# A change to a kernel

A Trainium2 kernel in raw Bass. Each change is traced through the code before it is run; then its result is given, and at the end why.

## The inputs

From the reference program:

~~~python
kernel_name = 'mk_conv_preact_d2_conv_nchw512_r4_cc65c7'
~~~

The reference program's inputs, by name, type and shape:

~~~text
x: float32 [32, 128, 16, 16]
L0_conv_grid1: float32 [128, 12]
L0_conv_base_w1: float32 [16, 128]
L0_conv_spline_w1: float32 [16, 128, 8]
L0_conv_scaler1: float32 [16, 128]
L0_conv_grid2: float32 [16, 12]
L0_conv_base_w2: float32 [128, 16]
L0_conv_spline_w2: float32 [128, 16, 8]
L0_conv_scaler2: float32 [128, 16]
L1_conv_w_pw1: float32 [256, 128]
L1_conv_w_pw2: float32 [128, 256]
L1_conv_star_scale: float32 [1]
L1_conv_star_bias: float32 [1]
L1_conv_rw_fc1_w: float32 [64, 128, 1, 1]
L1_conv_rw_fc1_b: float32 [64]
L1_conv_rw_conv_w: float32 [64, 64, 1, 1]
L1_conv_rw_conv_b: float32 [64]
L1_conv_rw_fc2_w: float32 [1024, 64, 1, 1]
L1_conv_rw_fc2_b: float32 [1024]
L1_conv_sp_fc1_w: float32 [64, 128, 3, 3]
L1_conv_sp_fc1_b: float32 [64]
L1_conv_sp_fc2_w: float32 [1024, 64, 3, 3]
L1_conv_sp_fc2_b: float32 [1024]
L1_conv_complex_weights: float32 [16, 9, 4, 2]
L1_conv_spatial_weights: float32 [16, 16, 4]
~~~

## The kernel

This version passes the check below. Parts that the changes do not touch are left out, as marked.

~~~python
from contextlib import ExitStack
import numpy as np
import concourse.bass as bass
from concourse import mybir
F32 = mybir.dt.float32
F16 = mybir.dt.float16
BF16 = mybir.dt.bfloat16
I32 = mybir.dt.int32
ALU = mybir.AluOpType
ACT = mybir.ActivationFunctionType
AX = mybir.AxisListType.X
P = 128
NB = 32
C = 128
SIDE = 16
HW = SIDE * SIDE
MED = 2 * C
NF = 4
HID = 64
TAPS = 9
KH = 16
KNOTS = 12
ORDER = 3
NK = KNOTS - 1 - ORDER
GROUP = 4
EPS = 1e-5
FMAX = 3.4028235e38
IT = 4
NIT = NB // IT
PAIRS = 5
GROUPS = 6
LEFT_PART = [0, 0, 0, 1, 1, 2]
RIGHT_PART = [0, 1, 2, 0, 1, 0]
BLOCK = 32
LOOP = 7
X_CHUNKS = 8
HALF = NB // 2
NPAIR = HALF // 2
def pair_tap(p):
    return min(2 * p, TAPS - 2)
def slots():
    inner = range(1, SIDE // 2)
    half = SIDE // 2
    found = [((0, 0), (0, half)), ((half, 0), (half, half))]
    for first in (0, 1):
        for ky in range(first, SIDE, 2):
            found += [((ky, kx), (ky, kx)) for kx in inner]
        for ky in range(first, half, 2):
            if ky:
                found += [((ky, kx), (ky, kx)) for kx in (0, half)]
    assert len(found) == P
    return found
def constants():
    half = SIDE // 2
    fs = half + 1
    ident = np.eye(P)
    group = np.kron(np.eye(P // GROUP), np.full((GROUP, GROUP), 1.0 / GROUP))
    h, w = np.divmod(np.arange(HW), SIDE)
    forward = np.zeros((P, 2, 2, 64))
    inverse = np.zeros((2, 64, 2, P))
    sym = np.zeros((SIDE, fs, 2, 2, P))
    for n, (fa, fb) in enumerate(slots()):
        odd, col = divmod(n, 64)
        real = fa != fb
        for part, (ky, kx) in enumerate((fa, fb)):
            angle = 2 * np.pi * (ky * h + kx * w) / SIDE
            wave = np.cos(angle) if real or part == 0 else -np.sin(angle)
            forward[:, odd, part, col] = wave[:P] / SIDE
            inverse[part, col, odd] = wave[:P] * (1 if real else 2) / SIDE
            re_im = 0 if real else part
            if real or kx not in (0, half):
                sym[ky, kx, re_im, part, n] = 1
            else:
                sym[ky, kx, re_im, part, n] = 0.5
                sym[(SIDE - ky) % SIDE, kx, re_im, part, n] = 0.5 if re_im == 0 else -0.5
    sym = sym.reshape(2, SIDE * fs // 2, 2, 2 * P).transpose(1, 0, 2, 3).reshape(SIDE * fs // 2, -1)
    return {
        "ident": ident, "group": group, "apart": ident - group, "forward": forward.reshape(P, -1),
        "inverse": inverse.reshape(P, -1), "sym": sym,
    }
class Steps:
    def __init__(self, eng, sem):
        self.eng, self.sem, self.base, self.n = eng, sem, 0, 0
    def did(self, ins):
        ins.then_inc(self.sem, 1)
        self.n += 1
    def settle(self):
        self.eng.wait_ge(self.sem, self.base + self.n)
    def then(self, ins):
        self.did(ins)
        self.settle()
    def enter(self, start, i, per):
        self.base, self.n = start + i * per, 0
    def leave(self, start, rounds, per):
        assert self.n == per, self.n
        self.base, self.n = start + rounds * per, 0
EARLY = {"ident": P, "group": P, "apart": P, "grid1": KNOTS, "spline1": NK * KH, "base1": KH, "scaler1": KH}
KAN2 = {"grid2": KNOTS, "spline2": NK * C, "base2": C, "scaler2": C}
LATER = {"conv": TAPS * HID, "rw1": HID, "pw1": MED, "rwc": P, "pw2": MED, "logit_bias": 32, "hidden_bias": 3,
         "star": 2, "forward": 4 * 64, "inverse": 2 * P, "pixel_filters": 2 * NF}
SYM = {"sym": 4 * 2 * P, "filters": 2 * 2 * NF}
def columns(pack, name):
    lo = sum(list(pack.values())[:list(pack).index(name)])
    return slice(lo, lo + pack[name])
def build(nc, x, early, kan2, later, sym, branch_r, branch_s, out):
    ctx = ExitStack()
    with ctx:
        def sb(name, shape, dt=F32):
            return ctx.enter_context(nc.sbuf_tensor(name, shape, dt))
        def ps(name, shape, dt=F32):
            return ctx.enter_context(nc.psum_tensor(name, shape, dt))
        def sem(name):
            return ctx.enter_context(nc.semaphore(name))
# ... lines 114 to 119 left out
        def of(tensor, pack, name):
            return tensor[:, columns(pack, name)]
# ... lines 122 to 126 left out
        rwc_t = of(later_sb, LATER, "rwc")
# ... lines 128 to 172 left out
        r1 = sb("r1", [P, 512])
        s_all = sb("s_all", [P, NIT, 2, SIDE, SIDE])
        r2 = sb("r2", [P, 2, HW], BF16)
        r2_sum = sb("r2_sum", [P, NIT, 2])
# ... lines 177 to 200 left out
        bank = [ps(f"bank{n}", [P, 512])[:, :] for n in range(8)]
# ... lines 202 to 220 left out
        rw1_done, conv_done, rwc_done = sem("rw1_done"), sem("conv_done"), sem("rwc_done")
        r1_ready, s1_ready, r2_ready = sem("r1_ready"), sem("s1_ready"), sem("r2_ready")
        sums_ready, logits_done, copied, turned, soft_in, soft_exp = (sem(n) for n in (
            "sums_ready", "logits_done", "copied", "turned", "soft_in", "soft_exp"))
# ... lines 225 to 227 left out
        dft_done, xt_done, w_done, spec_ready, sw_ready = (sem(n) for n in (
            "dft_done", "xt_done", "w_done", "spec_ready", "sw_ready"))
        terms_ready, prod_ready, qt_ready, y_done, y_ready = (sem(n) for n in (
            "terms_ready", "prod_ready", "qt_ready", "y_done", "y_ready"))
        sp_done, sp_added, folded_done, folded_ready, waves_ready, fin_ready, stored = (sem(n) for n in (
            "sp_done", "sp_added", "folded_done", "folded_ready", "waves_ready", "fin_ready", "stored"))
        def one(ap, n):
            if isinstance(n, int):
                return ap[:, n]
            return ap[:, bass.ds(n, 1)].squeeze(1)
        def half_of(half):
            return slice(half * HALF, (half + 1) * HALF)
        def pixels(t):
            return t.rearrange("p k (h w) -> p k h w", w=SIDE)
        def of_part(half, part, last):
            rows = rt_cols[:, half].rearrange("p m (q g f) b -> p (m q) g (f b)", q=4, f=NF)
            first = LEFT_PART.index(part)
            return rows[:, :, first, :] if last is None else rows[:, :, first + 1:last + 1, :]
# ... lines 246 to 251 left out
            def load(n):
                sp.dma_start(x_all[:, n * k:(n + 1) * k, :],
                             x[n * k:(n + 1) * k].rearrange("b c h w -> c b (h w)")).then_inc(in_x[n], 16)
# ... lines 255 to 281 left out
            def places(half, layer):
                n = (C, KH)[layer]
                images = half_of(half)
                pool.wait_ge(inv_ready, 2)
                pool.wait_ge(dist_ready[half], layer + 1)
                for k in range(1, ORDER + 1):
                    m = KNOTS - k
                    pool.tensor_tensor(k_rel[0:n, k - 1, 0:m, images], k_dist[0:n, 0:m, images],
                                       k_inv[0:n, layer, k - 1, 0:m].unsqueeze(2).broadcast_to([n, m, HALF]), ALU.mult).then_inc(rel_ready[half], 1)
# ... lines 291 to 312 left out
            def products(i):
                pool.wait_ge(terms_ready, 3 * i + 3)
                if not isinstance(i, int) or i >= 1:
                    pool.wait_ge(y_done, i)
                halved = [t[:, :, :, :].rearrange("p m a (o s) -> p m a o s", o=2) for t in (t_re, t_im)]
                pool.tensor_tensor(prod[:, :, :, 0, :], halved[0][:, :, 0], halved[1][:, :, 1], ALU.subtract).then_inc(prod_ready, 1)
                pool.tensor_tensor(prod[:, :, :, 1, :], halved[0][:, :, 1], halved[1][:, :, 0], ALU.add).then_inc(prod_ready, 1)
            def unfold(i):
                pool.wait_ge(folded_ready, 2 * i + 2)
                if not isinstance(i, int) or i >= 1:
                    pool.wait_ge(fin_ready, i)
                pool.tensor_tensor(waves[:, 0, :], folded[:, 0, :], folded[:, 1, :], ALU.add).then_inc(waves_ready, 1)
                pool.tensor_tensor(waves[:, 1, :], folded[:, 0, :], folded[:, 1, :], ALU.subtract).then_inc(waves_ready, 1)
                pool.wait_ge(waves_ready, 2 * i + 2)
                pool.wait_ge(sp_added, i + 1)
                pool.tensor_tensor(one(x_all, i), one(x_all, i), waves[:, :, :].rearrange("p u s -> p (u s)"), ALU.add).then_inc(fin_ready, 1)
# ... lines 329 to 336 left out
        def _(act):
            act.dma_start(kan2_sb[:, :], kan2).then_inc(in_kan2, 16)
            tables = Steps(act, tables_set)
            def ahead(function):
                tables.settle()
                tables.did(act.activation(scratch[:, :], eps[:, 0:1], function))
            act.wait_ge(const_set, 1)
            ahead(ACT.Sqrt)
            def deviation(half, n):
                act.wait_ge(const_set, 1)
                act.wait_ge(var_ready[half], n)
                act.activation(small[:, 0, half_of(half)], gm_var[half], ACT.Sqrt, bias=eps[:, 0:1]).then_inc(std_ready[half], 1)
            def sigmoid_sum(half, layer):
                n, sums = ((KH, kan_hid), (C, kan_out))[layer]
                act.wait_ge(kan_done[half], layer + 1)
                act.activation(k_in[0:n, 1, half_of(half)], sums[half][0:n, :], ACT.Sigmoid).then_inc(kan_sig[half], 1)
            def sigmoid_in(half, layer):
                n = (C, KH)[layer]
                act.wait_ge(kan_in[half], layer + 1)
                act.activation(k_in[0:n, 1, half_of(half)], k_in[0:n, 0, half_of(half)], ACT.Sigmoid).then_inc(kan_sig[half], 1)
# ... lines 357 to 370 left out
            def z_high(it, images=range(IT)):
                for k in images:
                    b = it * IT + k
                    act.activation(z_all[:, b, 0, :], x_all[:, b, :], ACT.Identity,
                                   bias=coef[:, 3, b:b + 1], scale=coef[:, 2, b:b + 1]).then_inc(zh_ready[it], 1)
            def route_hidden(it):
                act.wait_ge(rw1_done, it + 1)
                if it >= 1:
                    act.wait_ge(rwc_done, it)
                act.activation(r1[:, :], bank[2 + it % 2], ACT.Relu, bias=bias_col[:, 1:2], scale=w_max[:, 1:2]).then_inc(r1_ready, 1)
            def conv_hidden(it):
                act.wait_ge(conv_done, it + 1)
                for j in range(2):
                    act.activation(s_all[:, it, j].rearrange("p h w -> p (h w)"), bank[it % 2][:, j * HW:(j + 1) * HW], ACT.Relu,
                                   bias=bias_col[:, 0:1], scale=w_max[:, 0:1], accum_out=win[:, 1, 1, it, j:j + 1]).then_inc(s1_ready, 1)
            def second_hidden(it):
                act.wait_ge(rwc_done, it + 1)
                if it >= 1:
                    act.wait_ge(r2_ready, 2 * it)
                for j in range(2):
                    act.activation(r2[:, j, :], bank[5 + it % 2][:, j * HW:(j + 1) * HW], ACT.Relu,
                                   bias=bias_col[:, 2:3], accum_out=r2_sum[:, it, j:j + 1]).then_inc(r2_ready, 1)
            act.wait_ge(coef_ready[0], 1)
            z_high(0, (0, 1))
            z_high(1)
            z_high(2)
            route_hidden(0)
            z_high(3)
            deviation(1, 1)
            conv_hidden(0)
            act.wait_ge(filt_done, 2)
            act.activation(filters[:, :], bank[4].bitcast(BF16)[:, 0:512], ACT.Identity).then_inc(filt_ready, 1)
            second_hidden(0)
            sigmoid_in(1, 0)
            route_hidden(1)
            conv_hidden(1)
            second_hidden(1)
            sigmoid_sum(1, 0)
            sigmoid_in(1, 1)
            route_hidden(2)
            conv_hidden(2)
            second_hidden(2)
            sigmoid_sum(1, 1)
            ahead(ACT.Sqrt)
# ... lines 415 to 419 left out
            conv_hidden(3)
            second_hidden(3)
            z_high(5)
            route_hidden(4)
            conv_hidden(4)
            second_hidden(4)
            def logits_copy(half):
                act.wait_ge(logits_done, half + 1)
                if half:
                    act.wait_ge(turned, 1)
                act.activation(by_image[:, :, :].rearrange("p s m -> p (s m)"), bank[7 - 7 * half], ACT.Identity).then_inc(copied, 1)
            def exponentials(half):
                act.wait_ge(soft_in, half + 1)
                act.activation(logit, logit, ACT.Exp).then_inc(soft_exp, 1)
            def repeated_part(half, part):
                act.wait_ge(rt_ready, 3 * half + part + 1)
                copies = of_part(half, part, (2, 4)[part])
                act.activation(copies, of_part(half, part, None).unsqueeze(2).broadcast_to(list(copies.shape)), ACT.Identity).then_inc(rt_dup, 1)
            def relu_square(i):
                act.wait_ge(v_done, i + 1)
                if not isinstance(i, int) or i >= 1:
                    act.wait_ge(sq_ready, i)
                act.activation(relu_v[:, :], bank[0], ACT.Relu, scale=w_max[:, 2:3]).then_inc(relu_ready, 1)
                act.wait_ge(relu_ready, i + 1)
                if not isinstance(i, int) or i >= 1:
                    act.wait_ge(xp_ready, i)
                act.activation(sq_v[:, :], relu_v[:, :], ACT.Square).then_inc(sq_ready, 1)
            def spectrum(i):
                act.wait_ge(dft_done, i + 1)
                if not isinstance(i, int) or i >= 1:
                    act.wait_ge(terms_ready, 3 * i)
                act.activation(spec[:, :, :, :].rearrange("p m a s -> p (m a s)"), bank[2], ACT.Identity).then_inc(spec_ready, 1)
            def spatial_mix(i):
                act.wait_ge(w_done, i + 1)
                if not isinstance(i, int) or i >= 1:
                    act.wait_ge(qt_ready, i)
                act.activation(swt[:, :, :], mixed_pixel, ACT.Identity).then_inc(sw_ready, 1)
            def route_copy(n):
                act.wait_ge(rt_done, n + 1)
                if not isinstance(n, int) or n >= 1:
                    act.wait_ge(w_done, 2 * n)
                act.activation(route[:, :, :], bank[7][:, 0:2 * P].rearrange("p (m c) -> p m c", m=2), ACT.Identity).then_inc(rt_out, 1)
            def y_copy(i):
                act.wait_ge(y_done, i + 1)
                if not isinstance(i, int) or i >= 1:
                    act.wait_ge(folded_done, i)
                act.activation(y_sb[:, :, :].rearrange("p a d -> p (a d)"), bank[1][:, 0:2 * C], ACT.Identity).then_inc(y_ready, 1)
            def folded_copy(i):
                act.wait_ge(folded_done, i + 1)
                if not isinstance(i, int) or i >= 1:
                    act.wait_ge(waves_ready, 2 * i)
                act.activation(folded[:, 0, :], bank[7][:, 2 * P:3 * P], ACT.Identity,
                               bias=one(coef[:, 1, :].unsqueeze(2), i)).then_inc(folded_ready, 1)
                act.activation(folded[:, 1, :], bank[7][:, 3 * P:], ACT.Identity).then_inc(folded_ready, 1)
            logits_copy(0)
            z_high(6)
            exponentials(0)
            route_hidden(5)
            conv_hidden(5)
            second_hidden(5)
            z_high(7)
            repeated_part(0, 0)
            repeated_part(0, 1)
            route_hidden(6)
            conv_hidden(6)
            second_hidden(6)
            relu_square(0)
            route_copy(0)
            route_hidden(7)
            spectrum(0)
            relu_square(1)
            conv_hidden(7)
            spatial_mix(0)
            second_hidden(7)
            def round_of(i, pair, j, between=None):
                relu_square(i + 2)
                spectrum(i + 1)
                spatial_mix(i + 1)
                if j == 0:
                    route_copy(pair + 1)
                if between:
                    between()
                y_copy(i)
                folded_copy(i)
            round_of(0, 0, 0)
            round_of(1, 0, 1)
            round_of(2, 1, 0)
            round_of(3, 1, 1, lambda: logits_copy(1))
            round_of(4, 2, 0)
            round_of(5, 2, 1)
            exponentials(1)
            round_of(6, 3, 0)
# ... lines 512 to 530 left out
        def _(dve):
# ... lines 532 to 540 left out
            def inverses(layer, n, grid):
                for k in range(1, ORDER + 1):
                    steps.did(tt(k_den[0:n, layer, k - 1, 0:KNOTS - k], grid[:, k:KNOTS], grid[:, 0:KNOTS - k], ALU.subtract))
                steps.settle()
                for k in range(1, ORDER + 1):
                    last = dve.reciprocal(k_inv[0:n, layer, k - 1, 0:KNOTS - k], k_den[0:n, layer, k - 1, 0:KNOTS - k])
                    if k < ORDER:
                        steps.did(last)
                last.then_inc(inv_ready, 1)
# ... lines 550 to 552 left out
            def statistics(start, stop):
                k = NB // X_CHUNKS
                for b in range(start, stop):
                    if b % k == 0:
                        dve.wait_ge(in_x[b // k], 16)
                    dve.bn_stats(stats[:, b, :], x_all[:, b, :]).then_inc(stats_in[b // HALF], 1)
# ... lines 559 to 573 left out
            def group_spread(half, n):
                images = half_of(half)
                dve.wait_ge(gm_out[half], n)
                steps.did(dve.tensor_scalar(t6[:, images], gm_dev[half], (0.5, 1.0)[n - 1], None, ALU.mult))
                if n == 1:
                    steps.did(dve.tensor_scalar(g_mean[:, images], gm_mean[half], 0.5, None, ALU.mult))
                else:
                    steps.did(tt(g_mean[:, images], coef[:, 1, images], gm_mean[half], ALU.subtract))
                steps.settle()
                steps.then(tt(t4[:, images], t6[:, images], t6[:, images], ALU.mult))
                tt(t5[:, images], t4[:, images], var[:, images], ALU.add).then_inc(gm_in[half], 1)
            def inverse_deviation(half, n):
                images = half_of(half)
                dve.wait_ge(std_ready[half], n)
                steps.then(dve.reciprocal(small[:, 7, images], small[:, 0, images]))
            def kan_input(half):
                images = half_of(half)
                inverse_deviation(half, 1)
                steps.then(tt(t1[:, images], t6[:, images], small[:, 7, images], ALU.mult))
                steps.did(tt(nan_mask[:, images], t1[:, images], t1[:, images], ALU.is_equal))
                steps.then(dve.tensor_scalar(t2[:, images], t1[:, images], FMAX, -FMAX, ALU.min, ALU.max))
                dve.copy_predicated(k_in[:, 0, images], nan_mask[:, images], t2[:, images]).then_inc(kan_in[half], 1)
                dve.wait_ge(kan_in[half], 1)
# ... lines 597 to 618 left out
            def kan_hidden(half):
                images = half_of(half)
                dve.wait_ge(kan_sig[half], 2)
                tt(k_in[0:KH, 0, images], kan_hid[half][0:KH, :], k_in[0:KH, 1, images], ALU.mult).then_inc(kan_in[half], 1)
                dve.wait_ge(kan_in[half], 2)
            def image_coefficients(half):
                ca, cb = (coef[:, n, half_of(half)] for n in range(2))
                images = half_of(half)
                dve.wait_ge(kan_sig[half], 4)
                steps.then(tt(t1[:, images], k_in[:, 1, images], small[:, 7, images], ALU.mult))
                steps.did(tt(t2[:, images], t6[:, images], t1[:, images], ALU.mult))
                steps.then(dve.tensor_scalar(ca, t1[:, images], 1.0, None, ALU.add))
                tt(mean[:, images], t2[:, images], mean[:, images], ALU.add).then_inc(gm_in[half], 1)
                steps.did(dve.scalar_tensor_tensor(out=cb, in0=g_mean[:, images], scalar=-1.0, in1=t1[:, images], op0=ALU.mult, op1=ALU.mult))
                steps.then(tt(t3[:, images], ca, ca, ALU.mult))
                steps.did(tt(var[:, images], t3[:, images], var[:, images], ALU.mult))
                steps.settle()
            def z_coefficients(half):
                images = half_of(half)
                ca, cb, cza, czb = (coef[:, n, images] for n in range(4))
                inverse_deviation(half, 2)
                steps.did(tt(cza, ca, small[:, 7, images], ALU.mult))
                tt(czb, g_mean[:, images], small[:, 7, images], ALU.mult).then_inc(coef_ready[half], 1)
                dve.wait_ge(coef_ready[half], 1)
                steps.settle()
# ... lines 644 to 647 left out
            for n, span in enumerate(spans):
                dve.tensor_reduce(maxima[:, n:n + 1], later_sb[:, span], AX, ALU.max, apply_absolute_value=True).then_inc(max_cols, 1)
            kan_input(0)
            kan_layer(0, 0)
            dve.wait_ge(max_rows, 1)
            steps.then(dve.tensor_reduce(maxima_t[:, 0:1], bank[0][0:3, 128:256], AX, ALU.max))
            dve.tensor_scalar(maxima_d[:, :], ident[0:3, 0:3], maxima_t[:, 0:1], None, ALU.mult).then_inc(max_diag, 1)
            kan_hidden(0)
            dve.wait_ge(max_done, 1)
# ... lines 657 to 665 left out
            def z_high(it, images):
                for k in images:
                    b = it * IT + k
                    dve.tensor_scalar(z_all[:, b, 0, :], x_all[:, b, :], coef[:, 2, b:b + 1], coef[:, 3, b:b + 1],
                                      ALU.mult, ALU.add).then_inc(zh_ready[it], 1)
            def z_low(it):
                for k in range(IT):
                    b = it * IT + k
                    steps.did(dve.tensor_scalar(z32[:, k, :], x_all[:, b, :], coef[:, 2, b:b + 1], coef[:, 3, b:b + 1], ALU.mult, ALU.add))
                steps.settle()
                dve.wait_ge(zh_ready[it], IT)
                images = slice(it * IT, (it + 1) * IT)
                tt(z_all[:, images, 1, :], z32[:, :, :], z_all[:, images, 0, :], ALU.subtract).then_inc(zl_ready, 1)
            def edges(lo, hi):
                dve.wait_ge(s1_ready, 2 * hi)
                flat = s_all[:, lo:hi].rearrange("p n j h w -> p (n j) h w")
                r, c = (t[:, lo:hi].rearrange("p n j e -> p (n j) e") for t in (rows, cols_sum))
                steps.did(dve.tensor_reduce(r, flat[:, :, 0:SIDE:SIDE - 1, :], AX, ALU.add))
                steps.did(dve.tensor_reduce(c, flat[:, :, :, 0:SIDE:SIDE - 1].rearrange("p n h e -> p n e h"), AX, ALU.add))
                steps.did(dve.tensor_copy(corners[:, lo:hi].rearrange("p n j a e -> p (n j) a e"),
                                          flat[:, :, 0:SIDE:SIDE - 1, 0:SIDE:SIDE - 1]))
            def windows(half):
                its = slice(half * NIT // 2, (half + 1) * NIT // 2)
                steps.settle()
                sums = win[:, :, :, its, :]
                bar = bars[:, :, :, its, :]
                total = sums[:, 1, 1]
                r, c = rows[:, its], cols_sum[:, its]
                for k, e in ((0, 1), (2, 0)):
                    steps.did(tt(sums[:, 1, k], total, c[:, :, :, e], ALU.subtract))
                    steps.did(tt(sums[:, k, 1], total, r[:, :, :, e], ALU.subtract))
                    for ex in range(2):
                        steps.did(tt(bar[:, e, ex], r[:, :, :, e], corners[:, its, :, e, ex], ALU.subtract))
                steps.settle()
                for k, e in ((0, 1), (2, 0)):
# ... lines 701 to 723 left out
            windows(0)
            def image_sums(half):
                dve.wait_ge(zeroed, 4)
                if half:
                    dve.wait_ge(logits_done, 1)
                dve.wait_ge(win_done, half + 1)
                steps.settle()
                its = slice(half * NIT // 2, (half + 1) * NIT // 2)
                dve.wait_ge(r2_ready, 2 * its.stop)
                win_b = win_p[:, :, :].rearrange("p q (n g j) -> p q n g j", g=2, j=2)[:, :, its]
                taps = win[:, :, :, :, :].rearrange("p a b n j -> p (a b) n j")[:, :, its]
                r2_b = r2_p[:, :].rearrange("p (n g j) -> p n g j", g=2, j=2)[:, its]
                for g in range(2):
                    rows_g = slice(HID * g, HID * g + HID)
                    for u in range(2):
                        rows_u = slice(HID * u, HID * u + HID)
                        dve.tensor_scalar(win_b[rows_u, 0:4, :, g, :], taps[rows_g, u:8:2], 1.0 / HW, None, ALU.mult).then_inc(sums_ready, 1)
                    dve.tensor_scalar(win_b[HID:P, 4, :, g, :], taps[rows_g, 8], 1.0 / HW, None, ALU.mult).then_inc(sums_ready, 1)
                    dve.tensor_scalar(r2_b[:, :, g, :], r2_sum[rows_g, its, :], 1.0 / HW, None, ALU.mult).then_inc(sums_ready, 1)
            by_filter = logit.rearrange("p (q f) b -> p q f b", f=NF)
            over = [P, 8, NF, NPAIR]
            sm = rt_max[:, 0]
            def logits(half):
                dve.wait_ge(turned, half + 1)
                tt(logit, bank[7 - 7 * half][:, 0:16 * HALF].rearrange("p (t b) -> p t b", b=NPAIR),
                   bias_t.unsqueeze(2).broadcast_to([P, 32, NPAIR]), ALU.add).then_inc(logits_read, 1)
            def centred(half):
                dve.wait_ge(logits_read, half + 1)
                steps.then(dve.tensor_reduce(sm, by_filter.rearrange("p q f b -> p q b f"), AX, ALU.max))
                tt(by_filter, by_filter, sm.unsqueeze(2).broadcast_to(over), ALU.subtract).then_inc(soft_in, 1)
            def routing(half):
                dve.wait_ge(soft_exp, half + 1)
                steps.then(dve.tensor_reduce(sm, by_filter.rearrange("p q f b -> p q b f"), AX, ALU.add))
                steps.then(dve.reciprocal(rt_max[:, 1], sm))
                steps.then(tt(by_filter, by_filter, rt_max[:, 1].unsqueeze(2).broadcast_to(over), ALU.mult))
            def routing_part(half, part):
                own = of_part(half, part, None)
                left = rt_res.rearrange("p (q f) b -> p q (f b)", f=NF)
                src = left if part else logit.rearrange("p (q f) b -> p q (f b)", f=NF)
                if part == 0:
                    dve.wait_ge(rt_zeroed, 1)
                dve.tensor_copy(own, src).then_inc(rt_ready, 1)
                if part < 2:
                    dve.wait_ge(rt_ready, 3 * half + part + 1)
                    steps.then(tt(left, src, own, ALU.subtract))
            def halves(i, p):
                dve.wait_ge(sq_ready, i + 1)
                if not isinstance(i, int) or i >= 2:
                    dve.wait_ge(xt_done, i - 1)
                dve.tensor_scalar(xp[p].rearrange("p t m -> p (t m)"), sq_v, star[:, 0:1],
                                  star[:, 1:2], ALU.mult, ALU.add).then_inc(xp_ready, 1)
                dve.wait_ge(xp_ready, i + 1)
                if not isinstance(i, int) or i >= 1:
                    dve.wait_ge(dft_done, i)
                    dve.wait_ge(eo_ready, i)
# ... lines 779 to 781 left out
            def terms(i):
                dve.wait_ge(spec_ready, i + 1)
                dve.wait_ge(w_done, i + 1)
                if not isinstance(i, int) or i >= 1:
                    dve.wait_ge(prod_ready, 2 * i)
                wide_shape = [P, 2, 2, P - 2]
                tt(t_re[:, :, :, 2:P], spec[:, :, :, 2:P], mixed_slot[:, :, 0, 2:P].unsqueeze(2).broadcast_to(wide_shape), ALU.mult).then_inc(terms_ready, 1)
                tt(t_im[:, :, :, 2:P], spec[:, :, :, 2:P], mixed_slot[:, :, 1, 2:P].unsqueeze(2).broadcast_to(wide_shape), ALU.mult).then_inc(terms_ready, 1)
                tt(t_re[:, :, :, 0:2], spec[:, :, :, 0:2], mixed_slot[:, :, :, 0:2], ALU.mult).then_inc(terms_ready, 1)
            def spatial(i):
                dve.wait_ge(sw_ready, i + 1)
                dve.wait_ge(xt_done, i + 1)
                if not isinstance(i, int) or i >= 1:
                    dve.wait_ge(sp_done, i)
                tt(qt[:, :, :], bank[5].rearrange("p (m s) -> p m s", m=2), swt[:, :, :], ALU.mult).then_inc(qt_ready, 1)
            def finish(i):
                dve.wait_ge(sp_done, i + 1)
                dve.scalar_tensor_tensor(out=one(x_all, i), in0=one(x_all, i), scalar=one(coef[:, 0, :].unsqueeze(2), i),
                                         in1=bank[6][:, 0:HW], op0=ALU.mult, op1=ALU.add).then_inc(sp_added, 1)
            image_sums(0)
            z_low(5)
# ... lines 803 to 815 left out
            def round_of(i, p):
                halves(i + 2, p)
                terms(i + 1)
                spatial(i + 1)
                finish(i)
# ... lines 821 to 862 left out
        def _(pe):
            mm = pe.matmul
            def turn(dst, src, n):
                return pe.transpose(dst, src, ident[0:n, 0:n])
            def group_means(half, n):
                pe.wait_ge(gm_in[half], 2 * n - 1)
                src = (small[:, 1, half_of(half)], mean[:, half_of(half)])[n - 1]
                for dst, w in ((gm_dev[half], apart), (gm_mean[half], group)):
                    last = mm(dst, w, src, start=True, stop=True)
                last.then_inc(gm_out[half], 1)
            def group_variances(half, n):
                pe.wait_ge(gm_in[half], 2 * n)
                mm(gm_var[half], group, small[:, 6, half_of(half)], start=True, stop=True).then_inc(var_ready[half], 1)
            def kan_sums(half, layer):
                n, w, dst, outputs = ((C, kan1_t, kan_hid[half], KH), (KH, kan2_t, kan_out[half], C))[layer]
                pe.wait_ge(kan_w_ready, 2)
                for k in range(NK + 1):
                    if k in (0, NK):
                        pe.wait_ge(kan_rhs[half], 2 * layer + 1 + k // NK)
                    for o in range(0, outputs, 32):
                        outs = slice(o, min(o + 32, outputs))
                        last = mm(dst[outs, :], w[:, k, outs], k_rhs[0:n, k, half_of(half)], start=(k == 0), stop=(k == NK))
                last.then_inc(kan_done[half], 1)
            def stir(n):
                for _ in range(n):
                    mm(bank[1][:, 0:P], group, ident, start=True, stop=True)
            pe.wait_ge(in_early, 16)
            pe.wait_ge(in_x[2], 16)
# ... lines 891 to 896 left out
            for part in range(2):
                for k in range(4):
                    u, c = divmod(k, 2)
                    last = mm(bank[5][:, part * NF:(part + 1) * NF], sym_sb[:, u, c, part * P:(part + 1) * P],
                              cw_sb[:, u, c:2 * NF:2], start=(k == 0), stop=(k == 3))
            last.then_inc(filt_done, 1)
# ... lines 903 to 907 left out
            pe.wait_ge(const_set, 3)
            mm(bank[0][:, 256:259], ones[:, :], maxima_d[:, :], start=True, stop=True).then_inc(max_done, 1)
            stir(16)
            kan_sums(0, 1)
# ... lines 912 to 920 left out
            def taps(it, n, lo=0, hi=TAPS + 1):
                u = it % 2
                w, part = passes[n]
                if n == 0 and lo == 0:
                    pe.wait_ge(zh_ready[it], IT)
                    if it >= 2:
                        pe.wait_ge(r1_ready, it - 1)
                        pe.wait_ge(s1_ready, 2 * it - 2)
                        pe.wait_ge(r2_ready, 2 * it - 2)
                if part == 1 and lo == 0:
                    pe.wait_ge(zl_ready, it + 1)
                order = [TAPS] + ([*around, centre] if n == 2 else [centre, *around])
                for t in order[lo:hi]:
                    dy, dx = (t // 3 - 1, t % 3 - 1) if t < TAPS else (0, 0)
                    rows_in, cols_in = (slice(max(d, 0), SIDE + min(d, 0)) for d in (dy, dx))
                    rows_out, cols_out = (slice(max(-d, 0), SIDE + min(-d, 0)) for d in (dy, dx))
                    for g in range(2):
                        b = it * IT + 2 * g
                        dst = pixels(bank[2 + u if t == TAPS else u][HID * g:HID * g + HID, :].rearrange("p (k s) -> p k s", k=2))
                        last = mm(dst[:, :, rows_out, cols_out], w[:, t, :], pixels(z_all[:, b:b + 2, part, :])[:, :, rows_in, cols_in],
                                  start=(n == 0 and t in (TAPS, centre)), stop=(n == 2 and t in (TAPS, centre)))
                    if n == 2 and t == TAPS:
                        last.then_inc(rw1_done, 1)
                    if n == 2 and t == centre:
                        last.then_inc(conv_done, 1)
            def second_pointwise(it):
                pe.wait_ge(r1_ready, it + 1)
                mm(bank[5 + it % 2], rwc_t, r1[:, :], start=True, stop=True).then_inc(rwc_done, 1)
            taps(0, 0)
            taps(0, 1)
            taps(0, 2, 0, 3)
            group_means(1, 1)
            taps(0, 2, 3)
            second_pointwise(0)
            pe.wait_ge(filt_cols, 2 * GROUPS)
            for n in range(4):
                last = pe.transpose(bank[4].bitcast(BF16)[:, n * P:(n + 1) * P], f_cols[:, n, :], ident_b[:, :])
            last.then_inc(filt_done, 1)
            taps(1, 0, 0, 5)
            group_variances(1, 1)
            taps(1, 0, 5)
            taps(1, 1)
            taps(1, 2)
            second_pointwise(1)
            taps(2, 0, 0, 7)
            kan_sums(1, 0)
# ... lines 967 to 983 left out
            def logits(half):
                pe.wait_ge(in_branch, 32)
                pe.wait_ge(sums_ready, 8 * (half + 1))
                for p in range(PAIRS):
                    for f in range(NF):
                        mm(bank[7 - 7 * half][NB * f:NB * f + NB, 0:MED], win_p[:, p, :], sp_t[:, p, f, :],
                           start=(p == 0), stop=(p == PAIRS - 1))
                for f in range(NF):
                    last = mm(bank[7 - 7 * half][NB * f:NB * f + NB, MED:2 * MED], r2_p[:, :], rwf_t[:, f, :], start=True, stop=True)
                last.then_inc(logits_done, 1)
            def turn_logits(half):
                pe.wait_ge(copied, half + 1)
                dst = bank[7 - 7 * half][:, 0:16 * HALF].rearrange("p (m j s f n) -> p s m j f n", j=2, s=2, f=NF, m=2)
                pick = ident.rearrange("p (f n j) -> p j f n", f=NF, j=2)[:, :, :, half * NPAIR:(half + 1) * NPAIR]
                for s in range(2):
                    for m in range(2):
                        last = mm(dst[:, s, m], by_image[:, s, m * P:(m + 1) * P], pick, start=True, stop=True)
                last.then_inc(turned, 1)
            logits(0)
            taps(5, 0)
            def expand(i):
                if not isinstance(i, int) or i >= 1:
                    pe.wait_ge(relu_ready, i)
                z = one(z_all, i)
                for t in range(2):
                    cols = slice(t * P, (t + 1) * P)
                    for n, (part, w) in enumerate(((0, pw1_h), (1, pw1_h), (0, pw1_l))):
                        last = mm(bank[0][:, t * MED:(t + 1) * MED], z[:, part, cols], w, start=(n == 0), stop=(n == 2))
                last.then_inc(v_done, 1)
            def transform(i, p):
                pe.wait_ge(eo_ready, i + 1)
                if not isinstance(i, int) or i >= 1:
                    pe.wait_ge(spec_ready, i)
                dst = bank[2].rearrange("p (m a s) -> p m a s", m=2, a=2)
                for odd in range(2):
                    for m in range(2):
                        last = mm(dst[:, m, :, 64 * odd:64 * odd + 64], eo[:, odd, m * P:(m + 1) * P], forward[:, odd, :, :],
                                  start=True, stop=True)
                last.then_inc(dft_done, 1)
                if not isinstance(i, int) or i >= 1:
                    pe.wait_ge(qt_ready, i)
                for m in range(2):
                    for t in range(2):
                        last = turn(bank[5][:, m * HW + t * P:m * HW + (t + 1) * P], xp[p][:, t, m * P:(m + 1) * P], P)
                last.then_inc(xt_done, 1)
            def mix(i, pair, j):
                pe.wait_ge(rt_out, pair + 1)
                if not isinstance(i, int) or i >= 1:
                    pe.wait_ge(terms_ready, 3 * i)
                    pe.wait_ge(sw_ready, i)
                for m in range(2):
                    for s in range(2):
                        start = BLOCK * (2 * j + s)
                        last = mm(bank[3 + s][:, m * HW:(m + 1) * HW], route[start:start + BLOCK, m, :],
                                  filters[start:start + BLOCK, (1 - s) * HW:(2 - s) * HW], start=True, stop=True)
                last.then_inc(w_done, 1)
            def turn_route(n, half):
                if isinstance(n, int) and n == 0:
                    pe.wait_ge(rt_ready, 3)
                    pe.wait_ge(rt_dup, 2)
                if not isinstance(n, int) or n >= 1:
                    pe.wait_ge(rt_out, n)
                if not isinstance(n, int) or n >= 2:
                    pe.wait_ge(folded_ready, 4 * (n - 1))
                for m in range(2):
                    last = mm(bank[7][:, m * P:(m + 1) * P], one(rt_cols[:, half, m].rearrange("p r b -> p b r"), n - half * NPAIR),
                              ident_b[:, :], start=True, stop=True)
                last.then_inc(rt_done, 1)
            def reduce(i):
                pe.wait_ge(prod_ready, 2 * i + 2)
                if not isinstance(i, int) or i >= 1:
                    pe.wait_ge(y_ready, i)
                for odd in range(2):
                    for m in range(2):
                        last = mm(bank[1][:, odd * C:(odd + 1) * C], prod[:, m, odd].rearrange("p a s -> p (a s)"), pw2_t[:, m, :],
                                  start=(m == 0), stop=(m == 1))
                last.then_inc(y_done, 1)
            def compose(i, turned_routes):
                pe.wait_ge(qt_ready, i + 1)
                if not isinstance(i, int) or i >= 1:
                    pe.wait_ge(sp_added, i)
                for m in range(2):
                    last = mm(bank[6][:, 0:HW], pw2_t[:, m, :], qt[:, m, :], start=(m == 0), stop=(m == 1))
                last.then_inc(sp_done, 1)
                pe.wait_ge(y_ready, i + 1)
                pe.wait_ge(rt_out, turned_routes)
                if not isinstance(i, int) or i >= 1:
                    pe.wait_ge(folded_ready, 2 * i)
                for odd in range(2):
                    last = mm(bank[7][:, (2 + odd) * P:(3 + odd) * P], y_sb[:, odd, :], inverse[:, odd, :], start=True, stop=True)
                last.then_inc(folded_done, 1)
            turn_logits(0)
            taps(5, 1)
            taps(5, 2)
            second_pointwise(5)
            for n in range(3):
                taps(6, n)
            second_pointwise(6)
            taps(7, 0)
            pe.wait_ge(s1_ready, 2 * (NIT - 1))
            expand(0)
            taps(7, 1)
            pe.wait_ge(logits_read, 1)
            turn_route(0, 0)
            taps(7, 2, 0, 5)
            pe.wait_ge(r1_ready, NIT - 1)
            pe.wait_ge(r2_ready, 2 * NIT - 2)
            transform(0, 0)
            expand(1)
            taps(7, 2, 5)
            second_pointwise(7)
            pe.wait_ge(filt_ready, 1)
            mix(0, 0, 0)
            def round_of(i, pair, j, half=0, between=None):
                if isinstance(i, int) and i == 0:
                    transform(1, 1)
                    expand(2)
                else:
                    if isinstance(i, int) and i == 4:
                        pe.wait_ge(copied, 2)
                    if isinstance(i, int) and i == 5:
                        pe.wait_ge(logits_read, 2)
                    expand(i + 2)
                    transform(i + 1, 1 - j)
                mix(i + 1, pair + j, 1 - j)
                if j == 0:
                    turn_route(pair + 1, half)
                if between:
                    between()
                if isinstance(i, int) and i == 0:
                    pe.wait_ge(s1_ready, 2 * NIT)
                reduce(i)
                if isinstance(i, int) and i == 0:
                    pe.wait_ge(r2_ready, 2 * NIT)
                compose(i, pair + 2)
            def logits_between():
                pe.wait_ge(relu_ready, 6)
                logits(1)
            def turn_between():
                pe.wait_ge(relu_ready, 7)
                turn_logits(1)
# ... lines 1125 to 1128 left out
            with pe.Fori(0, 4) as k:
                for n in range(4):
                    round_of(4 * k + HALF - 2 + n, 2 * k + NPAIR - 1 + n // 2, n % 2, 1)
            transform(NB - 1, 1)
            mix(NB - 1, NPAIR * 2 - 1, 1)
            reduce(NB - 2)
            compose(NB - 2, NB // 2)
            reduce(NB - 1)
            compose(NB - 1, NB // 2)
def packed(pack, rows, parts):
    assert list(parts) == list(pack)
    flat = [np.reshape(parts[name], (rows, pack[name])) for name in pack]
    return np.ascontiguousarray(np.concatenate(flat, axis=1))
def layout(inputs):
    given = {name.split("_conv_", 1)[-1]: np.asarray(a) for name, a in inputs.items()}
    con = {name: a.astype(np.float32) for name, a in constants().items()}
    twice = lambda a: np.concatenate([a, a])
    rwc = np.zeros((P, P), np.float32)
    rwc[:HID, :HID] = rwc[HID:, HID:] = given["rw_conv_w"][:, :, 0, 0].T
    early = packed(EARLY, P, {
        "ident": con["ident"], "group": con["group"], "apart": con["apart"], "grid1": given["grid1"],
        "spline1": given["spline_w1"].transpose(1, 2, 0), "base1": given["base_w1"].T, "scaler1": given["scaler1"].T,
    })
    kan2 = packed(KAN2, KH, {
        "grid2": given["grid2"], "spline2": given["spline_w2"].transpose(1, 2, 0),
        "base2": given["base_w2"].T, "scaler2": given["scaler2"].T,
    })
    later = packed(LATER, P, {
        "conv": given["sp_fc1_w"].reshape(HID, C, TAPS).transpose(1, 2, 0), "rw1": given["rw_fc1_w"][:, :, 0, 0].T,
        "pw1": given["w_pw1"].T, "rwc": rwc, "pw2": given["w_pw2"].reshape(C, 2, P).transpose(2, 1, 0),
        "logit_bias": np.concatenate([given["sp_fc2_b"], given["rw_fc2_b"]]).reshape(2, NF, 2, P)[:, :, :, None].transpose(4, 2, 3, 0, 1).repeat(2, axis=2),
        "hidden_bias": np.stack([twice(given[n]) for n in ("sp_fc1_b", "rw_fc1_b", "rw_conv_b")], axis=1),
        "star": np.broadcast_to(np.concatenate([given["star_scale"], given["star_bias"]]), (P, 2)),
        "forward": con["forward"], "inverse": con["inverse"],
        "pixel_filters": given["spatial_weights"].reshape(2, P, NF).transpose(1, 0, 2),
    })
    sym = packed(SYM, 72, {
        "sym": con["sym"], "filters": given["complex_weights"].reshape(2, 72, 2 * NF).transpose(1, 0, 2),
    })
    branch_r = given["rw_fc2_w"][:, :, 0, 0].T
    by_tap = given["sp_fc2_w"].reshape(NF * MED, HID, TAPS).transpose(2, 1, 0)
    branch_s = np.stack([by_tap[pair_tap(p):pair_tap(p) + 2].reshape(2 * HID, NF * MED) for p in range(PAIRS)], axis=1)
    return {"x": given["x"], "early": early, "kan2": kan2, "later": later, "sym": sym,
            "branch_r": np.ascontiguousarray(branch_r), "branch_s": branch_s.reshape(P, -1)}
def kernel(**inputs):
    import concourse.bacc as bacc
    from concourse.bass_utils import run_bass_kernel_spmd
    nc = bacc.Bacc("TRN2", target_bir_lowering=False, num_devices=1)
    arrays, args = {}, []
    for name, a in layout(inputs).items():
        arrays[f"in_{name}"] = a = np.ascontiguousarray(a)
        args.append(nc.dram_tensor(f"in_{name}", a.shape, mybir.dt.from_np(a.dtype), kind="ExternalInput").ap())
    args.append(nc.dram_tensor("out_0", (NB, C, SIDE, SIDE), F32, kind="ExternalOutput").ap())
    build(nc, *args)
    r = run_bass_kernel_spmd(nc, [arrays], core_ids=[0])
    return r.results[0]["out_0"]
~~~

## The check

Each version is built for the chip and then run in the instruction-level simulator with its race detector on. The run must end, and the outputs must be finite and agree with the reference within bounds. A version can fail by a data race, a semaphore race, a deadlock, NaN or inf, wrong values, a read of memory that it has not written, or a refusal by the build. The simulator fills memory that was never written with NaN and refuses most reads of bytes that still belong to an earlier tile.

## Change 1, to the kernel above

~~~diff
--- before.py
+++ after.py
@@ -388,7 +388,7 @@
                 if it >= 1:
                     act.wait_ge(r2_ready, 2 * it)
                 for j in range(2):
-                    act.activation(r2[:, j, :], bank[5 + it % 2][:, j * HW:(j + 1) * HW], ACT.Relu,
+                    act.activation(r2[:, j, :], bank[5 + j][:, 0:HW], ACT.Relu,
                                    bias=bias_col[:, 2:3], accum_out=r2_sum[:, it, j:j + 1]).then_inc(r2_ready, 1)
             act.wait_ge(coef_ready[0], 1)
             z_high(0, (0, 1))
@@ -489,8 +489,8 @@
             spectrum(0)
             relu_square(1)
             conv_hidden(7)
+            second_hidden(7)
             spatial_mix(0)
-            second_hidden(7)
             def round_of(i, pair, j, between=None):
                 relu_square(i + 2)
                 spectrum(i + 1)
@@ -739,7 +739,7 @@
                         rows_u = slice(HID * u, HID * u + HID)
                         dve.tensor_scalar(win_b[rows_u, 0:4, :, g, :], taps[rows_g, u:8:2], 1.0 / HW, None, ALU.mult).then_inc(sums_ready, 1)
                     dve.tensor_scalar(win_b[HID:P, 4, :, g, :], taps[rows_g, 8], 1.0 / HW, None, ALU.mult).then_inc(sums_ready, 1)
-                    dve.tensor_scalar(r2_b[:, :, g, :], r2_sum[rows_g, its, :], 1.0 / HW, None, ALU.mult).then_inc(sums_ready, 1)
+                    dve.tensor_scalar(r2_b[:, :, :, g], r2_sum[rows_g, its, :], 1.0 / HW, None, ALU.mult).then_inc(sums_ready, 1)
             by_filter = logit.rearrange("p (q f) b -> p q f b", f=NF)
             over = [P, 8, NF, NPAIR]
             sm = rt_max[:, 0]
@@ -945,7 +945,14 @@
                         last.then_inc(conv_done, 1)
             def second_pointwise(it):
                 pe.wait_ge(r1_ready, it + 1)
-                mm(bank[5 + it % 2], rwc_t, r1[:, :], start=True, stop=True).then_inc(rwc_done, 1)
+                if it >= 1:
+                    pe.wait_ge(r2_ready, 2 * it)
+                for g in range(2):
+                    rows_g = slice(HID * g, HID * g + HID)
+                    for k in range(2):
+                        last = mm(bank[5 + g][HID * k:HID * k + HID, 0:HW], rwc_t[rows_g, HID * k:HID * k + HID], r1[rows_g, k * HW:(k + 1) * HW],
+                                  start=True, stop=True)
+                last.then_inc(rwc_done, 1)
             taps(0, 0)
             taps(0, 1)
             taps(0, 2, 0, 3)
@@ -1010,7 +1017,7 @@
                     for n, (part, w) in enumerate(((0, pw1_h), (1, pw1_h), (0, pw1_l))):
                         last = mm(bank[0][:, t * MED:(t + 1) * MED], z[:, part, cols], w, start=(n == 0), stop=(n == 2))
                 last.then_inc(v_done, 1)
-            def transform(i, p):
+            def waves_of(i, p):
                 pe.wait_ge(eo_ready, i + 1)
                 if not isinstance(i, int) or i >= 1:
                     pe.wait_ge(spec_ready, i)
@@ -1020,12 +1027,18 @@
                         last = mm(dst[:, m, :, 64 * odd:64 * odd + 64], eo[:, odd, m * P:(m + 1) * P], forward[:, odd, :, :],
                                   start=True, stop=True)
                 last.then_inc(dft_done, 1)
-                if not isinstance(i, int) or i >= 1:
+            def turn_pixels(i, p):
+                if isinstance(i, int) and i == 0:
+                    pe.wait_ge(r2_ready, 2 * NIT)
+                else:
                     pe.wait_ge(qt_ready, i)
                 for m in range(2):
                     for t in range(2):
                         last = turn(bank[5][:, m * HW + t * P:m * HW + (t + 1) * P], xp[p][:, t, m * P:(m + 1) * P], P)
                 last.then_inc(xt_done, 1)
+            def transform(i, p):
+                waves_of(i, p)
+                turn_pixels(i, p)
             def mix(i, pair, j):
                 pe.wait_ge(rt_out, pair + 1)
                 if not isinstance(i, int) or i >= 1:
@@ -1088,7 +1101,7 @@
             taps(7, 2, 0, 5)
             pe.wait_ge(r1_ready, NIT - 1)
             pe.wait_ge(r2_ready, 2 * NIT - 2)
-            transform(0, 0)
+            waves_of(0, 0)
             expand(1)
             taps(7, 2, 5)
             second_pointwise(7)
@@ -1096,8 +1109,10 @@
             mix(0, 0, 0)
             def round_of(i, pair, j, half=0, between=None):
                 if isinstance(i, int) and i == 0:
-                    transform(1, 1)
+                    waves_of(1, 1)
+                    turn_pixels(0, 0)
                     expand(2)
+                    turn_pixels(1, 1)
                 else:
                     if isinstance(i, int) and i == 4:
                         pe.wait_ge(copied, 2)
@@ -1144,7 +1159,7 @@
     con = {name: a.astype(np.float32) for name, a in constants().items()}
     twice = lambda a: np.concatenate([a, a])
     rwc = np.zeros((P, P), np.float32)
-    rwc[:HID, :HID] = rwc[HID:, HID:] = given["rw_conv_w"][:, :, 0, 0].T
+    rwc[:HID, :HID] = rwc[HID:, HID:] = rwc[:HID, HID:] = rwc[HID:, :HID] = given["rw_conv_w"][:, :, 0, 0].T
     early = packed(EARLY, P, {
         "ident": con["ident"], "group": con["group"], "apart": con["apart"], "grid1": given["grid1"],
         "spline1": given["spline_w1"].transpose(1, 2, 0), "base1": given["base_w1"].T, "scaler1": given["scaler1"].T,
~~~

### Trace

1. The hunks in order:
- `second_hidden`: ACT reads `bank[5 + j][:, 0:HW]` in place of `bank[5 + it % 2][:, j * HW:...]`.
- ACT tail: `second_hidden(7)` moves ahead of `spatial_mix(0)`.
- `image_sums`: the destination becomes `r2_b[:, :, :, g]`.
- `second_pointwise`: four 64x64 matmuls into banks 5 and 6, plus a wait on `r2_ready`.
- `transform` is split into `waves_of` (bank 2, `dft_done`) and `turn_pixels` (bank 5, `xt_done`). Trip 0 waits `r2_ready` 16.
- PE tail: `waves_of(0, 0)` replaces `transform(0, 0)`.
- PE round 0: `waves_of(1, 1)`, `turn_pixels(0, 0)`, `expand(2)`, `turn_pixels(1, 1)`.
- `layout`: the off-diagonal blocks of `rwc` are filled.

2. Operands of the new matmuls. For g=0, k=0: weights `rwc_t[0:64, 0:64]`, moving `r1[0:64, 0:256]`, output bank 5 partitions 0:64. For g=0, k=1: weights `[0:64, 64:128]`, moving columns 256:512, output bank 5 partitions 64:128. For g=1 the weights and moving operand both start at partition 64 and the output is bank 6, partitions 0:64 and then 64:128. Each weight block is `rw_conv_w.T`, because all four quadrants are now filled. 256 fp32 columns are 1024 bytes, inside one bank. K and M are 64, at starts 0 or 64.

3. Can two row tiles collide in one bank? The Trainium skill's PSUM page states that two TensorE writes from different row tiles of one tiling mode into one bank and quadrant raise a collision. Row tile 0 writes only bank 5 and row tile 64 only bank 6. Within a bank, the two matmuls share a row tile and use different quadrants, so `start=True` of the second leaves the first's bits alone. Both are complete one-matmul groups anyway.

4. Data layout. `taps` puts image 2g+k at `r1` partition half g, column half k. After the new matmuls it sits in bank 5+g, partition half k. `second_hidden` with j=g writes `r2_sum[64k + c, it, g]`. In `image_sums` the loop variable names a partition half, hence k. The destination's dims are (p, n, g, j), and `r2_b[:, :, :, g]` fixes j=k and leaves n by g. The source `r2_sum[rows_g, its, :]` is [64, 4, 2], as is the destination. Column 4n+2g+k receives image 4n+2g+k, as before. The window terms come from `win` and are untouched.

5. Do the banks stay ordered between iterations? Each `second_pointwise` now writes both banks each time. For it=1 it waits `r2_ready >= 2`, for it=4 `>= 8`, for it=7 `>= 14`: both ACT reads of the prior iteration have completed. On the read side ACT waits `rwc_done >= it + 1`, put on the fourth matmul; the skill's TensorE page has matmuls complete in program order, so all four are covered. `r1` is overwritten only after `act.wait_ge(rwc_done, it)`. For it=0, no earlier second pointwise exists.

6. Does the new wait close a cycle? ACT runs `second_hidden(0)` before `route_hidden(1)`, `second_hidden(3)` before `route_hidden(4)`, and `second_hidden(6)` before `route_hidden(7)`. PE already waits `r1_ready >= it + 1`, which on ACT's queue lies behind `r2_ready` 2*it. No new dependency arises there. `deviation(1, 1)` holds ACT until `group_variances(1, 1)`, which PE issues before `second_pointwise(1)`.

7. Bank 6 is now first written by `second_pointwise(0)`, where formerly it was bank 5 only. Who held bank 6 then? The definitions of `gm_dev`, `gm_mean`, `gm_var`, `kan_hid` and `kan_out` are left out. Half 0 is finished: `taps(0, 0)` waits `zh_ready[0]`, behind `coef_ready[0]`. Half 1 is live, with `group_means(1, 1)` issued just before. Whether its results lie in bank 6 is not printed. Bank 5 was already overwritten here in full by the old code, so the filter sums of `filt_done` 1 meet the same write at the same place.

8. Tail of PE: taps(7, 2, 0, 5), waits `r1_ready` 7 and `r2_ready` 14, `waves_of(0, 0)`, `expand(1)`, rest of taps, `second_pointwise(7)`, `mix(0, 0, 0)`. `waves_of(0, 0)` writes bank 2, last read by `route_hidden(6)`, closed by `r1_ready` 7. It needs `eo_ready` 1, from `relu_square(0)` on ACT and then DVE, both ahead of anything needing iteration 7's second stage. `second_pointwise(7)` needs `r1_ready` 8. `route_hidden(7)` needs `rw1_done` 8, issued first in the n=2 pass. Bank 5 now belongs to iteration 7 as well, and no transpose has been put there yet.

9. ACT with the moved call: `spectrum(0)` needs `dft_done` 1; `relu_square(1)` needs `v_done` 2 and `xp_ready` 1; `conv_hidden(7)` needs `conv_done` 8; `second_hidden(7)` needs `rwc_done` 8. PE emits all of these but `xp_ready` 1, which is DVE's, before waiting on `r2_ready` 16. Then `spatial_mix(0)` needs `w_done` 1 from `mix(0, 0, 0)`, which waits only for `filt_ready` and `rt_out` 1. `mix(0)` writes banks 3 and 4; bank 3's last reader is `route_hidden(7)`, covered by `r1_ready` 8.

10. PE round 0. `waves_of(1, 1)` waits `eo_ready` 2 and `spec_ready` 1. `turn_pixels(0, 0)` waits `r2_ready` 16: both reads of `second_hidden(7)` are done, so bank 5 is free. `expand(2)` needs `relu_ready` 2, already met. `turn_pixels(1, 1)` waits `qt_ready` 1, from `spatial(0)`, which needs `sw_ready` 1 and `xt_done` 1. All have sources earlier in the queues.

11. One new edge: `xt_done` 1 now comes after PE's wait for `eo_ready` 2. If DVE ran `spatial(0)` before `halves(1, 1)`, PE and DVE would wait for ever. The DVE prologue is partly left out. `round_of` on DVE orders `halves(i + 2)`, `terms(i + 1)`, `spatial(i + 1)`; its continuation backwards puts `halves(1)` ahead of `spatial(0)`. In `halves(1)` the printed waits are `sq_ready` 2, `xp_ready` 2, `dft_done` 1 and `eo_ready` 1; the `xt_done` wait starts at i=2. The remainder of `halves` is left out.

12. Buffer lifetimes. `xp[0]` is read later than before, by `turn_pixels(0, 0)`. Its next writer, `halves(2, 0)`, waits `xt_done >= 1`. `xp[1]` is rewritten by `halves(3)` after `xt_done` 2. `eo` is rewritten by `halves(2)` after `dft_done` 2. `xt_done` still rises 1, 2 in image order on one engine, so `spatial(1)` at 2 means the second transpose.

13. Later rounds call `transform`, which runs both parts in the old order. A register-valued i takes the `else` and waits `qt_ready, i`; i=31 does too. `compose(0)` writes bank 6 after `r2_ready` 16, which covers its reader in j=1 of `second_hidden(7)`.

14. Weighing: the layout permutation is consistent across four places, and the row-tile and bank split obeys the collision rule. The riskiest new access is the transpose of image 0 into bank 5, closed by `pe.wait_ge(r2_ready, 2 * NIT)`. What stays open is bank 6 at iteration 0 against half 1's unprinted banks, and the DVE prologue order. Nothing printed leads to a failure, so the forecast is a pass.

Verdict before the run: it passes the check (chance of passing: 80 in 100).

### Result

The version passed the check. It also gave the right result on a Trainium2 chip.

## Why change 1 passed

A near version failed with a data race:

~~~text
PsumBankConflict: PSUM bank conflict (core 0): DVE READ(bank5) and the earlier Activation READ(bank5) both use PSUM bank 5, partitions 0-31, and nothing orders them: the earlier instruction is Activation instruction #101 and engine DVE is only synchronized with Activation instructions through #100.
Prior Instruction I-404 : ACT Activation wait:S[r2_ready]>=14 out=[dt.bfloat16@r2_set:[[512, 128], [1, 256]], dt.float32@r2_sum_set+14:[[16, 128], [1, 1]]] in=[dt.float32@bank5_set:[[512, 128], [1, 256]], dt.float32@later_sb_set+1314:[[1837, 128], [1, 1]], 1, 0] func=ActivationFunctionType.Relu  update:S[r2_ready]++1
[cut]
~~~

From that version to this one:

~~~diff
--- before.py
+++ after.py
@@ -490,6 +490,6 @@
             relu_square(1)
             conv_hidden(7)
+            second_hidden(7)
             spatial_mix(0)
-            second_hidden(7)
             def round_of(i, pair, j, between=None):
                 relu_square(i + 2)
@@ -1018,5 +1018,5 @@
                         last = mm(bank[0][:, t * MED:(t + 1) * MED], z[:, part, cols], w, start=(n == 0), stop=(n == 2))
                 last.then_inc(v_done, 1)
-            def transform(i, p):
+            def waves_of(i, p):
                 pe.wait_ge(eo_ready, i + 1)
                 if not isinstance(i, int) or i >= 1:
@@ -1028,5 +1028,8 @@
                                   start=True, stop=True)
                 last.then_inc(dft_done, 1)
-                if not isinstance(i, int) or i >= 1:
+            def turn_pixels(i, p):
+                if isinstance(i, int) and i == 0:
+                    pe.wait_ge(r2_ready, 2 * NIT)
+                else:
                     pe.wait_ge(qt_ready, i)
                 for m in range(2):
@@ -1034,4 +1037,7 @@
                         last = turn(bank[5][:, m * HW + t * P:m * HW + (t + 1) * P], xp[p][:, t, m * P:(m + 1) * P], P)
                 last.then_inc(xt_done, 1)
+            def transform(i, p):
+                waves_of(i, p)
+                turn_pixels(i, p)
             def mix(i, pair, j):
                 pe.wait_ge(rt_out, pair + 1)
@@ -1096,5 +1102,5 @@
             pe.wait_ge(r1_ready, NIT - 1)
             pe.wait_ge(r2_ready, 2 * NIT - 2)
-            transform(0, 0)
+            waves_of(0, 0)
             expand(1)
             taps(7, 2, 5)
@@ -1104,6 +1110,8 @@
             def round_of(i, pair, j, half=0, between=None):
                 if isinstance(i, int) and i == 0:
-                    transform(1, 1)
+                    waves_of(1, 1)
+                    turn_pixels(0, 0)
                     expand(2)
+                    turn_pixels(1, 1)
                 else:
                     if isinstance(i, int) and i == 4:
~~~

The riskiest change is that iteration 7's second stage now occupies bank 5 as well as bank 6. In the kernel before the change, `bank[5 + it % 2]` put iteration 7 in bank 6, so bank 5 could take image 0's transposes once `r2_ready` reached 14.

The version that passes holds them back: `turn_pixels(0, 0)` runs `pe.wait_ge(r2_ready, 2 * NIT)`, 16, before it writes bank 5. DVE's `spatial(0)` waits `sw_ready` 1 and `xt_done` 1. `second_hidden(7)` now precedes `spatial_mix(0)`, so both waits imply that its reads have ended.

The near version issued `transform(0, 0)` before `second_pointwise(7)`, and `spatial_mix(0)` before `second_hidden(7)`. In the message, I-404 waits `r2_ready` 14 and writes `r2_sum_set+14`: iteration 7, j = 0. DVE was synchronized only through Activation #100, likely `spatial_mix(0)`, while the read is #101. The DVE read is likely `spatial(0)`.

The rule comes from the message and the skill's PSUM page: two engines reading one bank and quadrant collide unless ordered. From the code, the near order also let `second_pointwise(7)` overwrite image 0's transposes; the message does not show that.

The trace in hindsight. The forecast was right. Step 10 decided it: `turn_pixels(0, 0)` waits `r2_ready` 16 = 2 × 8, and `spatial(0)` waits `xt_done` 1. Step 9 gives the new ACT order but does not name the DVE-against-ACT read pair. Steps 7 and 11 rested on left-out lines: the banks of half 1's statistics, and DVE's prologue order with the rest of `halves`. The passing run settles both for the simulator: no conflict in bank 6 and no deadlock over `xt_done`. The stated chip run gave the right result.

To carry over. When a change makes a pipeline stage use both PSUM banks in every iteration, recheck who takes over each bank after the last iteration. Check that the next user's wait covers the stage's final read, reads by a different engine included.
